# A change to a kernel

A Trainium2 kernel in Tile. Each change is traced through the code before it is run; then its result is given, and at the end why.

## The inputs

From the reference program:

~~~python
kernel_name = 'mk_cond_resid_d1_seqx_r4_586c96'
~~~

The reference program's inputs, by name, type and shape:

~~~text
x: float32 [128, 64, 1024]
cond_512: float32 [128, 128]
L0_cond_weights: float32 [4, 64, 64, 3]
L0_cond_biases: float32 [4, 64]
L0_cond_mod_w: float32 [4, 64, 128]
L0_cond_mod_b: float32 [4, 64]
~~~

## The kernel

This version passes the check below.

~~~python
from contextlib import ExitStack
import concourse.bass as bass
import concourse.tile as tile
from concourse import mybir
from concourse._compat import with_exitstack
F32 = mybir.dt.float32
AF = mybir.ActivationFunctionType
ALU = mybir.AluOpType
PSUM = bass.MemoryType.PSUM
NL = 4
C = 64
K = 3
EPS = 1e-8
SCALE = 1.0 / float((C * K**2) ** 0.5)
BLUR2 = [x / 32.0 for x in (1.0, 6.0, 15.0, 20.0, 15.0, 6.0, 1.0)]
@with_exitstack
def kernel_body(
    ctx: ExitStack,
    tc: tile.TileContext,
    x: bass.AP,
    x_ends: bass.AP,
    params_s: bass.AP,
    params_io: bass.AP,
    params_oi: bass.AP,
    out: bass.AP,
    out_ends: bass.AP,
):
    nc = tc.nc
    NP, P, NXC = x.shape
    B = 2 * NP
    NQ = B // 4
    HB = B // 2
    NT = 9
    T, Bo = slice(0, C), slice(C, P)
    HALF = (T, Bo)
    nc_v, nc_a, nc_g = nc.vector, nc.scalar, nc.gpsimd
    ctx.enter_context(tc.manual_schedule())
    const = ctx.enter_context(tc.tile_pool(name="const", bufs=1))
    setup = ctx.enter_context(tc.tile_pool(name="setup", bufs=2))
    wd_pool = ctx.enter_context(tc.tile_pool(name="wd_pool", bufs=4))
    s_pool = ctx.enter_context(tc.tile_pool(name="s_pool", bufs=4))
    r_pool = ctx.enter_context(tc.tile_pool(name="r_pool", bufs=4))
    wf_pool = ctx.enter_context(tc.tile_pool(name="wf_pool", bufs=3))
    tpool = ctx.enter_context(tc.tile_pool(name="tpool", bufs=4))
    mpool = ctx.enter_context(tc.tile_pool(name="mpool", bufs=2))
    gpool = ctx.enter_context(tc.tile_pool(name="gpool", bufs=2))
    opool = ctx.enter_context(tc.tile_pool(name="opool", bufs=4))
    ps_conv = ctx.enter_context(tc.tile_pool(name="ps_conv", bufs=2, space=PSUM))
    ps_w = ctx.enter_context(tc.tile_pool(name="ps_w", bufs=1, space=PSUM))
    ps_y = ctx.enter_context(tc.tile_pool(name="ps_y", bufs=1, space=PSUM))
    NM = NL * C
    par_s = const.tile([P, NM + B + 2 * NL], F32, name="par_s")
    par_io = const.tile([P, (NL + 1) * K * C], F32, name="par_io")
    par_oi = const.tile([P, NL * K * C + C], F32, name="par_oi")
    nc.sync.dma_start(par_s, params_s)
    nc.scalar.dma_start(par_io[T], params_io)
    nc.sync.dma_start(par_io[Bo], params_io)
    for rows in HALF:
        nc.sync.dma_start(par_oi[rows], params_oi)
    mwT = par_s[:, :NM].rearrange("s (l c) -> s l c", l=NL)
    styT = par_s[:, NM : NM + B]
    mb = par_s[:, NM + B : NM + B + NL]
    bb = par_s[:, NM + B + NL :]
    wio = par_io[:, : NL * K * C].rearrange("i (l k o) -> i l k o", l=NL, k=K)
    w1r = par_io[:, NL * K * C :].rearrange("i (k o) -> i k o", k=K)
    woi = par_oi[:, : NL * K * C].rearrange("o (l k i) -> o l k i", l=NL, k=K)
    idn = par_oi[:, NL * K * C :]
    NX = 4
    PL = NXC // 3
    Xs = [const.tile([P, NXC], F32, name=f"X{i}") for i in range(NX)]
    def load(p, planes=slice(0, 3)):
        if p < NP:
            at = slice(planes.start * PL, planes.stop * PL)
            nc.sync.dma_start(Xs[p % NX][:, at], x[p, :, at])
    one = const.tile([P, 1], F32, name="one")
    eps = const.tile([P, 1], F32, name="eps")
    Z = const.tile([P, 512], F32, name="Z")
    E = const.tile([P, NT, C], F32, name="E")
    w1s = const.tile([P, K + 1, K, C], F32, name="w1s")
    nc_v.memset(one, 1.0)
    nc_v.memset(Z, 0.0)
    nc_v.memset(eps, EPS)
    nc_a.activation(one, one, AF.Sqrt)
    for p in range(NX):
        load(p)
    Xe = const.tile([P, B, 8], F32, name="Xe")
    def unit(pool, name):
        if pool is ps_w:
            return [pool.tile([P, 512], F32, tag=f"u{r}", name=f"{name}_{r}") for r in range(2)]
        t = pool.tile([P, 2, 512], F32, tag="u", name=name)
        return [t[:, r, :] for r in range(2)]
    NB = 170
    Y = ps_y.tile([P, 2, 512], F32, name="Y")
    Y2 = {}
    def y_bank(p, s):
        return Y2[p][s] if p in Y2 else Y[:, s]
    def zeros_to_y(sets, n, p=0):
        for i in range(sets):
            rows = HALF[i % 2]
            for cols in HALF:
                nc.tensor.matmul(
                    y_bank(p, i % 2)[cols, :n], Z[rows, :C], Z[rows, :n], start=True, stop=True
                )
    sc, ssq, var, dm, nw = (
        const.tile([P, NL, B], F32, name=n) for n in ("sc", "ssq", "var", "dm", "nw")
    )
    wsq = const.tile([P, NL, K, C], F32, name="wsq")
    q2 = const.tile([P, NL, C], F32, name="q2")
    mbs = const.tile([P, NL], F32, name="mbs")
    def by_layer(ps, bs):
        n = bs.stop - bs.start
        return ps[:, : NL * n].rearrange("c (l b) -> c l b", l=NL)
    def mod_matmul(bs, ps):
        for l in range(NL):
            for cols in HALF:
                nc.tensor.matmul(
                    by_layer(ps, bs)[cols, l], mwT[:, l], styT[:, bs], start=True, stop=True
                )
    def mod_scale(bs, src, of=None):
        of = of or bs
        m = mbs[:, :, None].to_broadcast([P, NL, bs.stop - bs.start])
        src = by_layer(src, of)[:, :, bs.start - of.start : bs.stop - of.start]
        nc_v.scalar_tensor_tensor(sc[:, :, bs], src, SCALE, m, op0=ALU.mult, op1=ALU.add)
        nc_v.tensor_mul(ssq[:, :, bs], sc[:, :, bs], sc[:, :, bs])
    def var_matmul(bs, ps):
        for l in range(NL):
            for cols in HALF:
                nc.tensor.matmul(
                    by_layer(ps, bs)[cols, l], q2[T, l, :], ssq[T, l, bs], start=True, stop=True
                )
    def var_root(bs, src):
        nc_a.activation(nw[:, :, bs], by_layer(src, bs), AF.Sqrt, bias=eps)
        nc_v.tensor_scalar(var[:, :, bs], by_layer(src, bs), EPS, None, op0=ALU.add)
    def var_inverse(bs, ls=slice(0, NL)):
        nc_v.reciprocal(dm[:, ls, bs], nw[:, ls, bs])
    d2 = const.tile([P, 16], F32, name="d2")
    n2 = const.tile([P, 16], F32, name="n2")
    def newton(v, y, n):
        nc_v.tensor_mul(n, y, v)
        nc_v.scalar_tensor_tensor(n, n, -0.5, y, op0=ALU.mult, op1=ALU.mult)
        nc_v.scalar_tensor_tensor(y, n, 1.5, y, op0=ALU.add, op1=ALU.mult)
    def first_inverse(bs):
        nc_v.reciprocal(d2, nw[:, 2, bs])
        newton(var[:, 2, bs], d2, n2)
    def var_newton(bs, ls=slice(0, NL)):
        newton(var[:, ls, bs], dm[:, ls, bs], nw[:, ls, bs])
    ALT, ODD, DOWN = slice(0, 4, 2), slice(1, 4, 2), (slice(3, 4), slice(1, 2))
    tA, tB, tC, t0, t02, t3 = (
        const.tile([P, NQ, 2], F32, name=n) for n in ("tA", "tB", "tC", "t0", "t02", "t3")
    )
    def table(eng, t, bs, upper, lower, src, mul):
        qs = slice(bs.start // 4, bs.stop // 4)
        for rows, sel in ((T, upper), (Bo, lower)):
            sel = sel if isinstance(sel, tuple) else (sel,)
            n = 2 // len(sel)
            for i, s in enumerate(sel):
                v = src.rearrange("c (q s) -> c q s", s=4)[rows, :, s]
                dst = t[rows, qs, n * i : n * (i + 1)]
                if isinstance(mul, float):
                    eng.tensor_scalar_mul(dst, v, mul)
                else:
                    m = mul.rearrange("c (q s) -> c q s", s=4)[rows, :, s]
                    eng.tensor_mul(dst, v, m)
    def table_A(bs, d):
        table(nc_v, tA, bs, slice(0, 4, 3), slice(1, 3), sc[:, 3, bs], d)
    def table_B(bs):
        table(nc_g, tB, bs, ALT, DOWN, sc[:, 2, bs], sc[:, 1, bs])
    def table_0(bs):
        table(nc_g, t0, bs, ALT, ODD, sc[:, 0, bs], 1.0)
    def table_02(bs):
        table(nc_g, t02, bs, ALT, ODD, sc[:, 0, bs], -2.0)
    def table_C(bs):
        table(nc_g, tC, bs, slice(0, 2), slice(2, 4), dm[:, 1, bs], dm[:, 0, bs])
    def table_3(bs):
        table(nc_g, t3, bs, ALT, ODD, dm[:, 3, bs], var[:, 3, bs])
    def blur_scale():
        for i in range(K + 1):
            nc_a.activation(w1s[:, i], w1r, AF.Copy, scale=BLUR2[i])
    def blur_matmul(ps):
        for b in range(len(BLUR2)):
            w = w1s[:, min(b, len(BLUR2) - 1 - b)]
            for r, rows in enumerate(HALF):
                both = b % 2 == r
                src = w[rows, 0::2] if both else w[rows, 1]
                at = (b if both else b + 1) // 2
                for cols in HALF:
                    nc.tensor.matmul(
                        ps[r][cols, C * at : C * (at + 1 + both)],
                        idn[rows],
                        src,
                        start=(b == 0),
                        stop=(b == len(BLUR2) - 1),
                        skip_group_check=True,
                    )
    def blur_copy(ps, engs):
        for r, (i, j) in enumerate(((0, 5), (5, NT))):
            dst, src = E[:, i:j].rearrange("c e i -> c (e i)"), ps[r][:, : (j - i) * C]
            if engs[r] is nc_a:
                nc_a.copy(dst, src)
            else:
                engs[r].tensor_copy(dst, src)
    w3 = wio[:, 3]
    Wq = {}
    chain = {}
    def scaled_copy(eng, dst, src, f):
        if eng is nc_a:
            nc_a.activation(dst, src, AF.Copy, scale=f)
        else:
            eng.tensor_scalar(dst, src, f, None, op0=ALU.mult)
    def scale3(q, engs=(nc_a, nc_a)):
        wd = []
        for j in range(2):
            t = wd_pool.tile([P, K * C], F32, tag="wd", name=f"wd{q}_{j}")
            scaled_copy(
                engs[j], t, w3.rearrange("c k o -> c (k o)"), tA[:, q, j : j + 1]
            )
            wd.append(t)
        chain[q] = wd
    def stage1(q, pool=None, engs=(nc_a, nc_a), between=None):
        wd = chain[q]
        ps = unit(pool or ps_w, f"psS{q}")
        for k in range(K):
            for r, rows in enumerate(HALF):
                for c, cols in enumerate(HALF):
                    src = wd[c if r == 0 else 1 - c]
                    nc.tensor.matmul(
                        ps[r][cols, k * C : (k + K) * C],
                        woi[rows, 2, k, :],
                        src[rows, :],
                        start=(k == 0),
                        stop=(k == K - 1),
                        skip_group_check=True,
                    )
        if between:
            between()
        st = []
        for r in range(2):
            t = s_pool.tile([P, 5, C], F32, tag="S", name=f"S{q}_{r}")
            scaled_copy(
                engs[r], t.rearrange("c a o -> c (a o)"), ps[r][:, : 5 * C], tB[:, q, r : r + 1]
            )
            st.append(t)
        chain[q] = st
        return ps
    def stage2(q, pool=None, engs=(nc_a, nc_a), between=None):
        st = chain[q]
        ps = unit(pool or ps_w, f"psR{q}")
        for n, e in enumerate((-2, -1, 0, 1, 2, 3, 4, 5, 6)):
            if e % 2 == 0:
                a, lo, m = slice(0, 5, 2), e // 2 + 1, 3
            else:
                a, lo, m = slice(1, 4, 2), (e + 3) // 2, 2
            for r, rows in enumerate(HALF):
                for c, cols in enumerate(HALF):
                    src = st[c if r == 0 else 1 - c]
                    nc.tensor.matmul(
                        ps[r][cols, lo * C : (lo + m) * C],
                        E[rows, e // 2 + 1 + (e % 2) * 5, :],
                        src[rows, a, :],
                        start=(n == 0),
                        stop=(n == 8),
                        skip_group_check=True,
                    )
        if between:
            between()
        rt = []
        for r in range(2):
            t = r_pool.tile([P, 7, C], F32, tag="R", name=f"R{q}_{r}")
            scaled_copy(
                engs[r], t.rearrange("c t o -> c (t o)"), ps[r][:, : 7 * C], tC[:, q, r : r + 1]
            )
            rt.append(t)
        chain[q] = rt
        return ps
    def stage3(q, part, pool=None, engs=(nc_a, nc_a)):
        rt = chain[q]
        ps = unit(pool or ps_w, f"psW{q}_{part}")
        if part == 0:
            Wq[q] = (
                wf_pool.tile([P, 2, NT, C], F32, tag="Wf", name=f"Wf{q}"),
                wf_pool.tile([P, 3, 2, K, C], F32, tag="H", name=f"H{q}"),
            )
        W = Wq[q][0]
        t_lo, t_hi = ((0, 5), (5, 9))[part]
        order = (0, 1, 2) if part == 0 else (2, 1, 0)
        for k in order:
            lo, hi = max(t_lo, k), min(t_hi, 7 + k)
            for r, rows in enumerate(HALF):
                for c, cols in enumerate(HALF):
                    nc.tensor.matmul(
                        ps[r][cols, (lo - t_lo) * C : (hi - t_lo) * C],
                        woi[rows, 0, k, :],
                        rt[c][rows, lo - k : hi - k, :],
                        start=(k == order[0]),
                        stop=(k == order[-1]),
                        skip_group_check=True,
                    )
        for r in range(2):
            one, two = t0[:, q, r : r + 1], t02[:, q, r : r + 1]
            p3 = ps[r][:, : 6 * C].rearrange("c (g t o) -> c g t o", g=2, t=K)
            if part == 0:
                w3_ = W[:, r, :6, :].rearrange("c (g t) o -> c g t o", t=K)
                scaled_copy(engs[r], w3_[:, :, :2], p3[:, :, :2], one)
                scaled_copy(engs[r], W[:, r, 2, :], ps[r][:, 2 * C : 3 * C], two)
            else:
                scaled_copy(engs[r], W[:, r, 5:9:3, :], p3[:, :, 0], two)
                scaled_copy(
                    engs[r],
                    W[:, r, 6:8, :].rearrange("c t o -> c (t o)"),
                    ps[r][:, C : 3 * C],
                    one,
                )
        return ps
    def residual(q):
        W = Wq[q][0]
        for r in range(2):
            v = W[:, r, 4, :]
            nc_v.scalar_tensor_tensor(v, idn, t3[:, q, r : r + 1], v, op0=ALU.mult, op1=ALU.add)
    def combine(q):
        W, H_ = Wq[q]
        chain.pop(q)
        a, b, c = (W[:, :, i::K, :] for i in range(K))
        h1, h2, h3 = (H_[:, i] for i in range(3))
        nc_v.scalar_tensor_tensor(h2, c, -0.5, a, op0=ALU.mult, op1=ALU.add)
        residual(q)
        nc_v.scalar_tensor_tensor(h3, c, -1.5, h2, op0=ALU.mult, op1=ALU.add)
        nc_v.tensor_add(h1, h2, b)
        nc_v.tensor_sub(h2, h2, b)
        nc_v.scalar_tensor_tensor(h3, b, 2.0, h3, op0=ALU.mult, op1=ALU.add)
    NJ = 2 * NB + 2
    HO = 3 * NB
    Ts = {}
    Gs = {}
    part = {}
    SLOT = {0: 0, 4: 1, 1: 2, 2: 3, 3: 4}
    def plane(buf, i, first=0, n=NJ):
        if i == 3:
            i, first = 0, first + 1
        at = PL * (2 - i) + first
        return buf[:, at : at + n]
    def pre1(p, eng=nc_g):
        if p >= NP:
            return
        X = Xs[p % NX]
        Ts[p] = t = tpool.tile([P, 5, PL], F32, tag="T", name=f"T{p}")
        Gs[p] = g = gpool.tile([P, 3 * PL], F32, tag="G", name=f"G{p}")
        nc_v.scalar_tensor_tensor(
            g[:, PL:], X[:, : 2 * PL], 0.5, X[:, PL:], op0=ALU.mult, op1=ALU.subtract
        )
        nc_v.scalar_tensor_tensor(
            plane(g, 2), plane(X, 3), 0.5, plane(X, 2), op0=ALU.mult, op1=ALU.subtract
        )
        load(p + NX, slice(0, 1))
        eng.tensor_add(t[:, 2, :NJ], plane(g, 2), plane(g, 1))
        eng.tensor_sub(t[:, 3, :NJ], plane(g, 2), plane(g, 1))
    def pre2a(p, eng=nc_v):
        if p < NP:
            X, t = Xs[p % NX], Ts[p]
            eng.tensor_sub(t[:, 4, :NJ], plane(X, 3), plane(X, 1))
            load(p + NX, slice(1, 3))
    def pre2b(p):
        if p >= NP:
            return
        t, g = Ts[p], Gs.pop(p)
        a, b = plane(g, 2), plane(g, 0)
        both = lambda v, step: bass.AP(v.tensor, v.offset, [list(v.ap[0]), [step, 2], [1, NJ]])
        nc_v.tensor_sub(t[:, 0:2, :NJ], both(a, PL), both(b, 1))
    def pre2(p):
        pre2a(p)
        pre2b(p)
    def product(p, m, ps):
        W, H_ = Wq[p // 2]
        r0 = p % 2
        for g in range(3):
            for s, rows in enumerate(HALF):
                for h, cols in enumerate(HALF):
                    if m in (0, 4):
                        w = W[rows, r0, K * g + m // 2, :]
                    else:
                        w = H_[rows, m - 1, r0, g, :]
                    j = NB * h + g
                    nc.tensor.matmul(
                        ps[s][cols],
                        w,
                        Ts[p][rows, SLOT[m], j : j + NB],
                        start=(g == 0 and m not in (0, 4)),
                        stop=(g == 2),
                        skip_group_check=True,
                    )
    def m_tile(tag, p, shape=(2, NB)):
        return mpool.tile([P, *shape], F32, tag=tag, name=f"{tag}_{p}")
    def convA12(p):
        if p >= NP:
            return
        ps = ps_conv.tile([P, 2, 512], F32, tag="u", name=f"psA{p}")
        m = [ps[:, :, i * NB : (i + 1) * NB] for i in range(3)]
        product(p, 1, [m[0][:, s] for s in range(2)])
        product(p, 2, [m[1][:, s] for s in range(2)])
        part[p] = m
        if p == NP - 1:
            m1_copy(p)
    def m1_copy(p):
        m1s[p] = m_tile("m1", p)
        nc_a.activation(m1s[p], part[p][0], AF.Copy, scale=-1.0)
    m1s = {}
    def convA3(p):
        if p >= NP:
            return
        m = part[p]
        product(p, 3, [m[2][:, s] for s in range(2)])
        if p not in m1s:
            m1_copy(p)
        m1 = m1s.pop(p)
        m3 = m_tile("m3", p, (2, 2, NB))
        nc_a.activation(m3[:, :, 0, :], m[2], AF.Copy, scale=1.0 / 6.0)
        nc_a.activation(m3[:, :, 1, :], m[2], AF.Copy, scale=4.0 / 6.0)
        part[p] = (m1, m[1], m3)
    def seed1(p):
        if p >= NP:
            return
        m1, m2, m3 = part.pop(p)
        u, v = m_tile("u", p), m_tile("v", p)
        nc_v.scalar_tensor_tensor(u, m2, -1.0 / 3.0, m1, op0=ALU.mult, op1=ALU.add)
        nc_v.scalar_tensor_tensor(v, m2, 1.0 / 3.0, m1, op0=ALU.mult, op1=ALU.add)
        part[p] = m3, u, v
    def seed2(p):
        if p >= NP:
            return
        m3, u, v = part.pop(p)
        uu = u[:, :, None, :].to_broadcast([P, 2, 2, NB])
        blocks = lambda y: y[..., : 2 * NB].rearrange("c s (i j) -> c s i j", i=2)
        y1 = slice(2 * NB, 3 * NB)
        if p in Y2:
            ys = [(y_bank(p, s)[:, None, :], slice(s, s + 1)) for s in range(2)]
        else:
            ys = [(Y, slice(0, 2))]
        for y, k in ys:
            nc_v.tensor_add(blocks(y), uu[:, k], m3[:, k])
        for y, k in ys:
            nc_v.scalar_tensor_tensor(
                y[..., y1], m3[:, k, 0, :], 2.0, v[:, k], op0=ALU.mult, op1=ALU.add
            )
    def seed(p):
        seed1(p)
        seed2(p)
    os = {}
    def convB(p, between=None):
        product(p, 0, [y_bank(p, s)[:, :NB] for s in range(2)])
        if between:
            between()
        product(p, 4, [y_bank(p, s)[:, NB : 2 * NB] for s in range(2)])
        Ts.pop(p)
        os[p] = opool.tile([P, 2, HO], F32, tag="o", name=f"o{p}")
    def output(p, s, eng=nc_a, parts=((0, 3),)):
        b = 2 * p + s
        d3, add = dm[:, 3, b : b + 1], oc[:, b : b + 1]
        for i, j in parts:
            dst = os[p][:, s, i * NB : j * NB]
            src = y_bank(p, s)[:, i * NB : j * NB]
            if eng is nc_a:
                nc_a.activation(dst, src, AF.Identity, bias=add, scale=d3)
            else:
                eng.tensor_scalar(dst, src, d3, add, op0=ALU.mult, op1=ALU.add)
    def store(p, s):
        nc.sync.dma_start(out[p, :, s], os[p][:, s])
    raw = [const.tile([P, 2, 512], F32, name=f"raw{i}") for i in range(2)]
    turn = [0]
    def slot(matmuls, *ns):
        ps = unit(ps_w, "psE")
        matmuls(ps)
        turn[0] ^= 1
        r = raw[turn[0]]
        for i, n in enumerate(ns):
            nc_a.copy(r[:, i, :n], ps[i][:, :n])
    def last(i, n, j):
        return raw[turn[0]][:, i, : n * j].rearrange("c (b j) -> c b j", j=j)
    a1, b1s, c0f, c2f, Da, oc = (
        const.tile([P, B], F32, name=n) for n in ("a1", "b1s", "c0f", "c2f", "Da", "oc")
    )
    wsum = const.tile([P, 3, C], F32, name="wsum")
    cc = [const.tile([P, B], F32, name=f"cc{l}") for l in range(2)]
    def weight_sums():
        for i, w in enumerate((woi[:, 1], wio[:, 2], wio[:, 3])):
            nc_g.tensor_add(wsum[:, i, :], w[:, 0, :], w[:, 1, :])
            nc_g.tensor_add(wsum[:, i, :], wsum[:, i, :], w[:, 2, :])
    def vector_a1(bs):
        nc_g.tensor_mul(a1[:, bs], sc[:, 2, bs], sc[:, 1, bs])
    def vector_Da(bs):
        nc_g.tensor_mul(Da[:, bs], sc[:, 3, bs], dm[:, 2, bs])
    def with_bias(dst, v, l, bs):
        n = bs.stop - bs.start
        nc_g.tensor_mul(dst[:, bs], v[:, bs], bb[:, l : l + 1].to_broadcast([P, n]))
    def vector_c0(bs):
        with_bias(c0f, dm[:, 1], 0, bs)
    def vector_b1(bs):
        with_bias(b1s, sc[:, 2], 1, bs)
    def vector_c2(bs):
        with_bias(c2f, sc[:, 3], 2, bs)
    def const_matmul(l, bs, ps):
        src = c0f if l == 0 else cc[l - 1]
        for cols in HALF:
            nc.tensor.matmul(
                ps[cols, : bs.stop - bs.start], wsum[T, l, :], src[T, bs], start=True, stop=True
            )
    def const_of(l, bs):
        n = bs.stop - bs.start
        at = 2 * NB + 4 + l * n
        return Y[:, 0, at : at + n]
    def const_first(l, bs):
        src = c0f if l == 0 else cc[l - 1]
        for cols in HALF:
            nc.tensor.matmul(
                const_of(l, bs)[cols],
                wsum[T, l, :],
                src[T, bs],
                start=False,
                stop=True,
                skip_group_check=True,
            )
    def const_rest(l, bs, src):
        src = src[:, : bs.stop - bs.start]
        if l == 2:
            nc_v.tensor_mul(oc[:, bs], src, dm[:, 3, bs])
            nc_v.tensor_scalar(oc[:, bs], oc[:, bs], bb[:, 3:4], None, op0=ALU.add)
        else:
            add, f = ((b1s, 2.0), (c2f, 1.0))[l]
            nc_v.tensor_mul(cc[l][:, bs], src, (a1, Da)[l][:, bs])
            nc_v.scalar_tensor_tensor(
                cc[l][:, bs], add[:, bs], f, cc[l][:, bs], op0=ALU.mult, op1=ALU.add
            )
    Xm = const.tile([P, B, 8], F32, name="Xm")
    Xs0 = [Xm[:, :HB], Xm[:, HB:]]
    a0, c0, a2, c2 = (const.tile([P, HB], F32, name=n) for n in ("a0", "c0", "a2", "c2"))
    g1 = const.tile([P, 6, C], F32, name="g1")
    g3 = const.tile([P, 6, C], F32, name="g3")
    Ye = [const.tile([P, HB, 8], F32, name=f"Ye{s}") for s in range(2)]
    Ue = [const.tile([P, HB, 11], F32, name=f"Ue{s}") for s in range(2)]
    Ve = [const.tile([P, HB, 12], F32, name=f"Ve{s}") for s in range(2)]
    Oe = const.tile([P, B, 3], F32, name="Oe")
    def zeros():
        for t in Ye:
            nc_g.memset(t[:, :, 0:1], 0.0)
            nc_g.memset(t[:, :, 7:8], 0.0)
        for t in Ue:
            nc_g.memset(t[:, :, 0:1], 0.0)
            nc_g.memset(t[:, :, 10:11], 0.0)
        for t in Ve:
            nc_g.memset(t[:, :, 0:2], 0.0)
            nc_g.memset(t[:, :, 10:12], 0.0)
        nc_g.memset(g1, 0.0)
        nc_g.memset(g3, 0.0)
    def spread(t, n):
        return t[:, :, None].to_broadcast([P, t.shape[1], n])
    def blurred(g, src, k1, k3, part):
        for b, f in list(enumerate((k1, k3, k3, k1)))[2 * part : 2 * part + 2]:
            dst = g[:, b : b + K, :]
            nc_v.scalar_tensor_tensor(dst, src, f, dst, op0=ALU.mult, op1=ALU.add)
    def setup_x(h):
        bs = slice(h * HB, (h + 1) * HB)
        nc_v.tensor_tensor(Xm[:, bs], Xe[:, bs], spread(sc[:, 0, bs], 8), op=ALU.mult)
    def setup0():
        for rows, bs in ((T, slice(0, HB)), (Bo, slice(HB, B))):
            nc_v.tensor_mul(a0[rows], dm[rows, 1, bs], dm[rows, 0, bs])
            nc_v.tensor_copy(c0[rows], c0f[rows, bs])
    def setup1(part):
        blurred(g1, woi[:, 1], 0.25, 0.75, part)
    def setup2(part):
        blurred(g3, wio[:, 3], 0.125, 0.375, part)
    def setup3():
        for rows, bs in ((T, slice(0, HB)), (Bo, slice(HB, B))):
            nc_v.tensor_copy(a2[rows], Da[rows, bs])
            nc_v.tensor_copy(c2[rows], c2f[rows, bs])
    def ends_matmul(ps, n, taps, weight, moving):
        for i in range(taps):
            for r, rows in enumerate(HALF):
                for c, cols in enumerate(HALF):
                    nc.tensor.matmul(
                        ps[r][cols, : HB * n].rearrange("c (b j) -> c b j", j=n),
                        weight(i, r, c)[rows],
                        moving(i, r, c)[rows],
                        start=(i == 0),
                        stop=(i == taps - 1),
                    )
    def ends0(ps):
        ends_matmul(
            ps, 6, K, lambda i, r, c: wio[:, 0, i, :], lambda i, r, c: Xs0[c][:, :, i : i + 6]
        )
    def scaled(dst, s, n, a, c):
        nc_v.tensor_tensor(dst, last(s, HB, n), spread(a, n), op=ALU.mult)
        nc_v.tensor_tensor(dst, dst, spread(c, n), op=ALU.add)
    def rest0(s):
        scaled(Ye[s][:, :, 1:7], s, 6, a0, c0)
    def ends1(part):
        n = 5 - part
        def weight(i, r, c):
            return g1[:, 2 * i + (part if c == 0 else 1 - part), :]
        def moving(i, r, c):
            col = 2 - i + (c + part if c else 0)
            return Ye[c][:, :, col : col + n]
        return lambda ps: ends_matmul(ps, n, K, weight, moving)
    def rest1(part):
        n = 5 - part
        for h in range(2):
            bs = slice(h * HB, (h + 1) * HB)
            dst = Ue[h][:, :, 1 + part : 10 : 2]
            nc_v.tensor_tensor(dst, last(h, HB, n), spread(a1[:, bs], n), op=ALU.mult)
    def rest1_bias(h):
        bs = slice(h * HB, (h + 1) * HB)
        dst = Ue[h][:, :, 1:10]
        nc_v.scalar_tensor_tensor(
            dst, spread(b1s[:, bs], 9), 2.0, dst, op0=ALU.mult, op1=ALU.add
        )
        for rows, col in ((T, 1), (Bo, 9)):
            dst = Ue[h][rows, :, col]
            nc_v.scalar_tensor_tensor(
                dst, b1s[rows, bs], -0.25, dst, op0=ALU.mult, op1=ALU.add
            )
    def ends2(ps):
        ends_matmul(
            ps,
            8,
            K,
            lambda i, r, c: wio[:, 2, i, :],
            lambda i, r, c: Ue[c][:, :, i + r : i + r + 8],
        )
    def rest2(s):
        scaled(Ve[s][:, :, 2:10], s, 8, a2, c2)
    def ends3(ps):
        ends_matmul(
            ps,
            3,
            6,
            lambda i, r, c: g3[:, i, :],
            lambda i, r, c: Ve[c][:, :, i + 2 * c : i + 2 * c + 5 : 2],
        )
    def rest3():
        for h in range(2):
            bs = slice(h * HB, (h + 1) * HB)
            nc_v.tensor_tensor(Oe[:, bs], last(h, HB, 3), spread(dm[:, 3, bs], 3), op=ALU.mult)
    def rest3_bias():
        for rows, xs in ((T, slice(1, 4)), (Bo, slice(4, 7))):
            nc_v.scalar_tensor_tensor(
                Oe[rows], Oe[rows], bb[rows, 3:4], Xe[rows, :, xs], op0=ALU.add, op1=ALU.add
            )
        nc.sync.dma_start(out_ends, Oe.rearrange("c b j -> c (b j)"))
    PART = slice(0, 16), slice(16, 32), slice(32, B)
    pm = [unit(ps_conv, f"psM{i}") for i in range(2)]
    BOTH = nc_a, nc_v
    LATER = slice(PART[0].stop, B)
    Y2["fill"] = unit(ps_w, "psF")
    n_later = NL * (B - PART[0].stop)
    zeros_to_y(2, 512)
    nc_v.tensor_scalar_mul(mbs, mb, SCALE)
    mod_matmul(PART[0], pm[0][0])
    nc_a.activation(wsq[T, :2], wio[T, :2], AF.Square)
    nc_v.tensor_mul(wsq[T, 2:], wio[T, 2:], wio[T, 2:])
    blur_scale()
    zeros_to_y(4, 256)
    mod_scale(PART[0], pm[0][0])
    nc_v.tensor_add(q2[T], wsq[T, :, 0, :], wsq[T, :, 1, :])
    nc_v.tensor_add(q2[T], q2[T], wsq[T, :, 2, :])
    for table_of in (table_B, table_0, table_02):
        table_of(PART[0])
    var_matmul(PART[0], pm[0][1])
    var_root(PART[0], pm[0][1])
    psB = [Y[:, r] for r in range(2)]
    blur_matmul(psB)
    mod_matmul(LATER, pm[1][0])
    zeros_to_y(2, 256, "fill")
    weight_sums()
    first_inverse(PART[0])
    table_A(PART[0], d2)
    scale3(0, BOTH)
    blur_copy(psB, BOTH)
    stage1(0, None, BOTH)
    scale3(1)
    nc_a.copy(raw[0][:, 0, :n_later], pm[1][0][:, :n_later])
    var_inverse(PART[0])
    var_newton(PART[0])
    for of in (table_C, vector_c0, table_3, vector_a1, vector_Da, vector_b1, vector_c2):
        of(PART[0])
    scale3(2)
    zeros_to_y(2, 256)
    pre1(0, nc_v)
    mod_scale(PART[1], raw[0][:, 0], LATER)
    for of in (table_B, vector_a1, table_0, table_02, vector_b1, vector_c2):
        of(PART[1])
    stage2(0, None, BOTH)
    pre2a(0)
    zeros_to_y(2, 512)
    const_first(0, PART[0])
    const_rest(0, PART[0], const_of(0, PART[0]))
    stage3(0, 0, None, BOTH)
    var_matmul(PART[1], pm[1][1])
    stage1(1, ps_conv)
    const_first(1, PART[0])
    const_rest(1, PART[0], const_of(1, PART[0]))
    var_root(PART[1], pm[1][1])
    pre2b(0)
    stage3(0, 1, None, BOTH)
    stage1(2, ps_conv)
    const_first(2, PART[0])
    combine(0)
    const_rest(2, PART[0], const_of(2, PART[0]))
    stage2(1, ps_conv)
    convA12(0)
    convA3(0)
    pre1(1, nc_v)
    pre2a(1)
    stage3(1, 0)
    scale3(3)
    seed(0)
    pre1(2)
    convA12(1)
    stage3(1, 1)
    convA3(1)
    combine(1)
    pre2a(2)
    seed1(1)
    pre2b(1)
    pre1(3)
    REST = PART[2]
    n, n1 = (bs.stop - bs.start for bs in (REST, PART[1]))
    def var_and_constant(ps):
        var_matmul(REST, ps[0])
        const_matmul(0, PART[1], ps[1])
    SLOTS = {
        1: (var_and_constant, NL * n, n1),
        2: (lambda ps: const_matmul(1, PART[1], ps[0]), n1),
        3: (lambda ps: const_matmul(2, PART[1], ps[0]), n1),
        5: (lambda ps: const_matmul(0, REST, ps[0]), n),
        6: (lambda ps: const_matmul(1, REST, ps[0]), n),
        7: (lambda ps: const_matmul(2, REST, ps[0]), n),
        9: (ends0, HB * 6, HB * 6),
        12: (ends1(0), HB * 5, HB * 5),
        14: (ends1(1), HB * 4, HB * 4),
        19: (ends2, HB * 8, HB * 8),
        24: (ends3, HB * 3, HB * 3),
    }
    def after(side):
        return raw[turn[0]][:, side, :]
    def layers(i, j):
        return REST, slice(i, j)
    EXTRA = {
        (0, 1): lambda: mod_scale(REST, raw[0][:, 0], LATER),
        (1, 0): lambda: (table_B(REST), vector_a1(REST)),
        (1, 1): lambda: (var_root(REST, after(0)), const_rest(0, PART[1], after(1))),
        (2, 0): lambda: (var_inverse(*layers(2, 3)), table_0(REST), vector_b1(REST)),
        (2, 1): lambda: (const_rest(1, PART[1], after(0)), var_newton(*layers(2, 3))),
        (3, 0): lambda: (table_A(REST, dm[:, 2, REST]), table_02(REST), vector_c2(REST)),
        (3, 1): lambda: (const_rest(2, PART[1], after(0)), var_inverse(*layers(1, 2))),
        (4, 0): lambda: (var_inverse(*layers(0, 1)), vector_Da(REST)),
        (4, 1): lambda: (var_newton(*layers(0, 2)), table_C(REST), vector_c0(REST)),
        (5, 0): lambda: var_inverse(*layers(3, 4)),
        (5, 1): lambda: (
            const_rest(0, REST, after(0)),
            var_newton(*layers(3, 4)),
            table_3(REST),
        ),
        (6, 0): lambda: setup_x(0),
        (6, 1): lambda: const_rest(1, REST, after(0)),
        (7, 0): lambda: setup_x(1),
        (7, 1): lambda: const_rest(2, REST, after(0)),
        (8, 0): setup0,
        (9, 0): setup3,
        (9, 1): lambda: rest0(0),
        (10, 0): lambda: rest0(1),
        (10, 1): lambda: setup1(0),
        (11, 0): lambda: setup1(1),
        (12, 1): lambda: rest1(0),
        (14, 1): lambda: rest1(1),
        (15, 0): lambda: rest1_bias(0),
        (16, 0): lambda: rest1_bias(1),
        (17, 0): lambda: setup2(0),
        (17, 1): lambda: setup2(1),
        (19, 1): lambda: rest2(0),
        (20, 0): lambda: rest2(1),
        (24, 1): rest3,
        (25, 0): rest3_bias,
    }
    for q in range(NQ):
        p = 2 * q
        c, s = q + 2, q + 3
        if q == 1:
            nc.sync.dma_start(Xe, x_ends)
            zeros()
        if c < NQ:
            stage2(c)
        convB(p)
        output(p, 0)
        if c < NQ:
            stage3(c, 0)
        if q == NQ - 1:
            seed2(p + 1)
        output(p, 1, nc_a if q < NQ - 1 else nc_v)
        if q == NQ - 1:
            store(p, 0)
            store(p, 1)
            convB(p + 1)
            for i in (2, 0, 1):
                for r, eng in enumerate(BOTH):
                    output(p + 1, r, eng, ((i, i + 1),))
            for i in range(2):
                store(p + 1, i)
            break
        convA12(p + 2)
        if q:
            if q < NQ - 2:
                pre2(p + 3)
            store(p, 0)
            pre1(p + 4)
            store(p, 1)
            seed(p + 1)
            if q == NQ - 2:
                pre2(p + 3)
        else:
            store(p, 0)
            store(p, 1)
            seed2(p + 1)
            var_inverse(PART[1])
            var_newton(PART[1])
            table_A(PART[1], dm[:, 2, PART[1]])
            for of in (table_C, vector_c0, table_3, vector_Da):
                of(PART[1])
            pre2(p + 3)
            pre2b(p + 2)
            pre1(p + 4)
        EXTRA.get((q, 0), lambda: None)()
        if c < NQ:
            stage3(c, 1)
        convA3(p + 2)
        if q == NQ - 2:
            convA12(p + 3)
            convA3(p + 3)
        side = SLOTS.get(q)
        convB(p + 1, (lambda: slot(*side)) if side else None)
        if q == NQ - 2:
            seed(p + 2)
            seed1(p + 3)
        output(p + 1, 0)
        output(p + 1, 1, nc_a if q < NQ - 2 else nc_v)
        if c == NQ - 1:
            banks = unit(ps_w, "Y2")
            Y2[p + 2] = Y2[p + 4] = banks
            zeros_to_y(2, 2 * NB, p + 2)
        pre2(p + 4)
        store(p + 1, 0)
        pre1(p + 5)
        store(p + 1, 1)
        if q < NQ - 2:
            seed(p + 2)
        if s < NQ:
            stage1(s)
        if s + 1 < NQ:
            scale3(s + 1)
        if c < NQ:
                combine(c)
        EXTRA.get((q, 1), lambda: None)()
        if q < NQ - 2:
            convA12(p + 3)
            convA3(p + 3)
def kernel(x, cond_512, L0_cond_weights, L0_cond_biases, L0_cond_mod_w, L0_cond_mod_b):
    import numpy as np
    import concourse.bacc as bacc
    from concourse.bass_utils import run_bass_kernel_spmd
    x, cond, wts, bs, mw, mb = (
        np.asarray(a)
        for a in (x, cond_512, L0_cond_weights, L0_cond_biases, L0_cond_mod_w, L0_cond_mod_b)
    )
    B, _, L = x.shape
    zero = np.zeros_like(x[:, :, :1])
    ends = np.stack(
        [np.concatenate(e, 2) for e in ((zero, x[:, :, :7]), (x[:, :, L - 7 :], zero))]
    )
    NBL = 170
    PL = 2 * NBL + 4
    pad = np.pad(x, ((0, 0), (0, 0), (1, 3 * PL - 1 - L)))
    planes = pad.reshape(B, C, PL, 3).transpose(0, 1, 3, 2)[:, :, ::-1]
    twice = lambda a: np.concatenate([a, a], 0)
    flat = lambda a: a.reshape(C, -1)
    mod = mw.transpose(2, 0, 1)
    ins = {
        "x": planes.reshape(B // 2, 2 * C, 3 * PL),
        "x_ends": ends.transpose(0, 2, 1, 3).reshape(2 * C, -1, 8),
        "params_s": np.concatenate(
            [
                mod.reshape(mod.shape[0], -1),
                cond.T,
                twice(mb.T),
                twice(bs.T),
            ],
            1,
        ),
        "params_io": np.concatenate(
            [
                flat(wts.transpose(2, 0, 3, 1)),
                flat(wts[1].transpose(1, 2, 0)[:, ::-1]),
            ],
            1,
        ),
        "params_oi": np.concatenate(
            [flat(wts.transpose(1, 0, 3, 2)), np.eye(C, dtype=np.float32)], 1
        ),
    }
    nc = bacc.Bacc("TRN2", target_bir_lowering=False, num_devices=1)
    arrays, args = {}, []
    for name, a in ins.items():
        a = np.ascontiguousarray(a)
        arrays[f"in_{name}"] = a
        args.append(
            nc.dram_tensor(f"in_{name}", a.shape, mybir.dt.from_np(a.dtype), kind="ExternalInput").ap()
        )
    for i, shape in enumerate(([B // 2, 2 * C, 2, 3 * NBL], [2 * C, B * 3])):
        args.append(nc.dram_tensor(f"out_{i}", shape, F32, kind="ExternalOutput").ap())
    with tile.TileContext(nc) as tc:
        kernel_body(tc, *args)
    r = run_bass_kernel_spmd(nc, [arrays], core_ids=[0])
    rows, sides = (np.asarray(r.results[0][f"out_{i}"]) for i in range(2))
    rows = rows.reshape(B // 2, 2, C, 2, 3, NBL)[:, :, :, :, [0, 2, 1]]
    rows = rows.transpose(0, 3, 2, 1, 5, 4).reshape(B, C, 6 * NBL)
    sides = sides.reshape(2, C, B, 3).transpose(0, 2, 1, 3)
    return np.concatenate([sides[0], rows[:, :, : L - 6], sides[1]], 2)
~~~

## The check

Each version is built for the chip and then run in the instruction-level simulator with its race detector on. The run must end, and the outputs must be finite and agree with the reference within bounds. A version can fail by a data race, a semaphore race, a deadlock, NaN or inf, wrong values, a read of memory that it has not written, or a refusal by the build. The simulator fills memory that was never written with NaN and refuses most reads of bytes that still belong to an earlier tile. Tile gives a tile its slot at its first write; tiles of one tag take their slots in the order in which the code first writes them, while other ready work may be reordered; a deadlock over slots is found when the kernel is built. The race detector takes semaphore waits and drains, with what follows from them, as order. Queue order serves between TensorE's matmuls and transposes, except in the row-tile case below; on another engine it does not order a compute instruction's write after an earlier compute instruction's read, whatever the distance. It also counts as data races, when nothing orders them, two engines on one PSUM bank and 32-partition quadrant, reads included; two matmuls from different row tiles of one tiling mode into one bank and quadrant; and two Pool instructions in which different Q7 cores both read or both write the same 16 partitions, the cores being counted from each operand's start partition. A wait on an engine's compute instruction covers its earlier compute instructions. Most reads of SBUF or PSUM bytes last written under another tensor's name are refused, padding included.

## Change 1, to the kernel above

~~~diff
--- before.py
+++ after.py
@@ -351,8 +351,12 @@
             plane(g, 2), plane(X, 3), 0.5, plane(X, 2), op0=ALU.mult, op1=ALU.subtract
         )
         load(p + NX, slice(0, 1))
-        eng.tensor_add(t[:, 2, :NJ], plane(g, 2), plane(g, 1))
-        eng.tensor_sub(t[:, 3, :NJ], plane(g, 2), plane(g, 1))
+        def rest(eng):
+            eng.tensor_add(t[:, 2, :NJ], plane(g, 2), plane(g, 1))
+            eng.tensor_sub(t[:, 3, :NJ], plane(g, 2), plane(g, 1))
+        if eng is None:
+            return rest
+        rest(eng)
     def pre2a(p, eng=nc_v):
         if p < NP:
             X, t = Xs[p % NX], Ts[p]
@@ -397,49 +401,39 @@
         product(p, 1, [m[0][:, s] for s in range(2)])
         product(p, 2, [m[1][:, s] for s in range(2)])
         part[p] = m
-        if p == NP - 1:
-            m1_copy(p)
+        m1_copy(p)
     def m1_copy(p):
-        m1s[p] = m_tile("m1", p)
-        nc_a.activation(m1s[p], part[p][0], AF.Copy, scale=-1.0)
-    m1s = {}
+        m = part[p]
+        m1 = m_tile("m1", p)
+        nc_a.activation(m1, m[0], AF.Copy, scale=-1.0)
+        part[p] = (m1, *m[1:])
     def convA3(p):
-        if p >= NP:
-            return
-        m = part[p]
-        product(p, 3, [m[2][:, s] for s in range(2)])
-        if p not in m1s:
-            m1_copy(p)
-        m1 = m1s.pop(p)
-        m3 = m_tile("m3", p, (2, 2, NB))
-        nc_a.activation(m3[:, :, 0, :], m[2], AF.Copy, scale=1.0 / 6.0)
-        nc_a.activation(m3[:, :, 1, :], m[2], AF.Copy, scale=4.0 / 6.0)
-        part[p] = (m1, m[1], m3)
+        if p < NP:
+            m3 = part[p][2]
+            product(p, 3, [m3[:, s] for s in range(2)])
+    y1s = {}
+    def sum_of(out, x, f, y):
+        nc_v.scalar_tensor_tensor(out, x, f, y, op0=ALU.mult, op1=ALU.add)
     def seed1(p):
         if p >= NP:
             return
         m1, m2, m3 = part.pop(p)
         u, v = m_tile("u", p), m_tile("v", p)
-        nc_v.scalar_tensor_tensor(u, m2, -1.0 / 3.0, m1, op0=ALU.mult, op1=ALU.add)
-        nc_v.scalar_tensor_tensor(v, m2, 1.0 / 3.0, m1, op0=ALU.mult, op1=ALU.add)
-        part[p] = m3, u, v
+        y1s[p] = m_tile("y1", p)
+        sum_of(u, m2, -1.0 / 3.0, m1)
+        sum_of(v, m2, 1.0 / 3.0, m1)
+        sum_of(y1s[p], m3, 2.0 / 6.0, v)
+        part[p] = m3, u
     def seed2(p):
         if p >= NP:
             return
-        m3, u, v = part.pop(p)
-        uu = u[:, :, None, :].to_broadcast([P, 2, 2, NB])
-        blocks = lambda y: y[..., : 2 * NB].rearrange("c s (i j) -> c s i j", i=2)
-        y1 = slice(2 * NB, 3 * NB)
-        if p in Y2:
-            ys = [(y_bank(p, s)[:, None, :], slice(s, s + 1)) for s in range(2)]
-        else:
-            ys = [(Y, slice(0, 2))]
-        for y, k in ys:
-            nc_v.tensor_add(blocks(y), uu[:, k], m3[:, k])
-        for y, k in ys:
-            nc_v.scalar_tensor_tensor(
-                y[..., y1], m3[:, k, 0, :], 2.0, v[:, k], op0=ALU.mult, op1=ALU.add
-            )
+        m3, u = part.pop(p)
+        banks = [(slice(s, s + 1), y_bank(p, s)[:, None]) for s in range(2)]
+        if p not in Y2:
+            banks = [(slice(0, 2), Y)]
+        for i, f in enumerate((1.0 / 6.0, 4.0 / 6.0)):
+            for k, y in banks:
+                sum_of(y[..., i * NB : (i + 1) * NB], m3[:, k], f, u[:, k])
     def seed(p):
         seed1(p)
         seed2(p)
@@ -451,12 +445,12 @@
         product(p, 4, [y_bank(p, s)[:, NB : 2 * NB] for s in range(2)])
         Ts.pop(p)
         os[p] = opool.tile([P, 2, HO], F32, tag="o", name=f"o{p}")
-    def output(p, s, eng=nc_a, parts=((0, 3),)):
+    def output(p, s, eng=nc_a, parts=((0, 2), (2, 3))):
         b = 2 * p + s
         d3, add = dm[:, 3, b : b + 1], oc[:, b : b + 1]
         for i, j in parts:
             dst = os[p][:, s, i * NB : j * NB]
-            src = y_bank(p, s)[:, i * NB : j * NB]
+            src = y1s[p][:, s] if i == 2 else y_bank(p, s)[:, i * NB : j * NB]
             if eng is nc_a:
                 nc_a.activation(dst, src, AF.Identity, bias=add, scale=d3)
             else:
@@ -647,7 +641,6 @@
     pm = [unit(ps_conv, f"psM{i}") for i in range(2)]
     BOTH = nc_a, nc_v
     LATER = slice(PART[0].stop, B)
-    Y2["fill"] = unit(ps_w, "psF")
     n_later = NL * (B - PART[0].stop)
     zeros_to_y(2, 512)
     nc_v.tensor_scalar_mul(mbs, mb, SCALE)
@@ -665,22 +658,20 @@
     var_root(PART[0], pm[0][1])
     psB = [Y[:, r] for r in range(2)]
     blur_matmul(psB)
-    mod_matmul(LATER, pm[1][0])
-    zeros_to_y(2, 256, "fill")
     weight_sums()
     first_inverse(PART[0])
     table_A(PART[0], d2)
     scale3(0, BOTH)
     blur_copy(psB, BOTH)
-    stage1(0, None, BOTH)
-    scale3(1)
-    nc_a.copy(raw[0][:, 0, :n_later], pm[1][0][:, :n_later])
     var_inverse(PART[0])
     var_newton(PART[0])
     for of in (table_C, vector_c0, table_3, vector_a1, vector_Da, vector_b1, vector_c2):
         of(PART[0])
+    stage1(0, None, BOTH)
+    mod_matmul(LATER, pm[1][0])
+    scale3(1)
+    nc_a.copy(raw[0][:, 0, :n_later], pm[1][0][:, :n_later])
     scale3(2)
-    zeros_to_y(2, 256)
     pre1(0, nc_v)
     mod_scale(PART[1], raw[0][:, 0], LATER)
     for of in (table_B, vector_a1, table_0, table_02, vector_b1, vector_c2):
@@ -690,6 +681,7 @@
     zeros_to_y(2, 512)
     const_first(0, PART[0])
     const_rest(0, PART[0], const_of(0, PART[0]))
+    rest_of_1 = pre1(1, None)
     stage3(0, 0, None, BOTH)
     var_matmul(PART[1], pm[1][1])
     stage1(1, ps_conv)
@@ -697,6 +689,7 @@
     const_rest(1, PART[0], const_of(1, PART[0]))
     var_root(PART[1], pm[1][1])
     pre2b(0)
+    rest_of_1(nc_v)
     stage3(0, 1, None, BOTH)
     stage1(2, ps_conv)
     const_first(2, PART[0])
@@ -705,28 +698,33 @@
     stage2(1, ps_conv)
     convA12(0)
     convA3(0)
-    pre1(1, nc_v)
     pre2a(1)
+    pre1(2)
     stage3(1, 0)
     scale3(3)
     seed(0)
-    pre1(2)
+    pre2b(1)
     convA12(1)
     stage3(1, 1)
     convA3(1)
     combine(1)
     pre2a(2)
+    pre1(3)
     seed1(1)
-    pre2b(1)
-    pre1(3)
+    pre2b(2)
+    var_inverse(PART[1])
+    var_newton(PART[1])
+    table_A(PART[1], dm[:, 2, PART[1]])
+    for of in (table_C, vector_c0, table_3, vector_Da):
+        of(PART[1])
     REST = PART[2]
     n, n1 = (bs.stop - bs.start for bs in (REST, PART[1]))
     def var_and_constant(ps):
         var_matmul(REST, ps[0])
-        const_matmul(0, PART[1], ps[1])
+        const_matmul(1, PART[1], ps[1])
     SLOTS = {
-        1: (var_and_constant, NL * n, n1),
-        2: (lambda ps: const_matmul(1, PART[1], ps[0]), n1),
+        1: (lambda ps: const_matmul(0, PART[1], ps[0]), n1),
+        2: (var_and_constant, NL * n, n1),
         3: (lambda ps: const_matmul(2, PART[1], ps[0]), n1),
         5: (lambda ps: const_matmul(0, REST, ps[0]), n),
         6: (lambda ps: const_matmul(1, REST, ps[0]), n),
@@ -742,22 +740,24 @@
     def layers(i, j):
         return REST, slice(i, j)
     EXTRA = {
-        (0, 1): lambda: mod_scale(REST, raw[0][:, 0], LATER),
-        (1, 0): lambda: (table_B(REST), vector_a1(REST)),
-        (1, 1): lambda: (var_root(REST, after(0)), const_rest(0, PART[1], after(1))),
-        (2, 0): lambda: (var_inverse(*layers(2, 3)), table_0(REST), vector_b1(REST)),
-        (2, 1): lambda: (const_rest(1, PART[1], after(0)), var_newton(*layers(2, 3))),
-        (3, 0): lambda: (table_A(REST, dm[:, 2, REST]), table_02(REST), vector_c2(REST)),
-        (3, 1): lambda: (const_rest(2, PART[1], after(0)), var_inverse(*layers(1, 2))),
-        (4, 0): lambda: (var_inverse(*layers(0, 1)), vector_Da(REST)),
-        (4, 1): lambda: (var_newton(*layers(0, 2)), table_C(REST), vector_c0(REST)),
-        (5, 0): lambda: var_inverse(*layers(3, 4)),
-        (5, 1): lambda: (
-            const_rest(0, REST, after(0)),
-            var_newton(*layers(3, 4)),
-            table_3(REST),
+        (1, 1): lambda: (
+            mod_scale(REST, raw[0][:, 0], LATER),
+            const_rest(0, PART[1], after(0)),
         ),
-        (6, 0): lambda: setup_x(0),
+        (2, 0): lambda: (table_B(REST), vector_a1(REST)),
+        (2, 1): lambda: (var_root(REST, after(0)), const_rest(1, PART[1], after(1))),
+        (3, 0): lambda: (var_inverse(*layers(2, 3)), table_0(REST), vector_b1(REST)),
+        (3, 1): lambda: (const_rest(2, PART[1], after(0)), var_newton(*layers(2, 3))),
+        (4, 0): lambda: (
+            table_A(REST, dm[:, 2, REST]),
+            var_inverse(*layers(1, 2)),
+            table_02(REST),
+            vector_c2(REST),
+        ),
+        (4, 1): lambda: (var_inverse(*layers(0, 1)), vector_Da(REST)),
+        (5, 0): lambda: (var_newton(*layers(0, 2)), table_C(REST), vector_c0(REST)),
+        (5, 1): lambda: (const_rest(0, REST, after(0)), var_inverse(*layers(3, 4))),
+        (6, 0): lambda: (var_newton(*layers(3, 4)), table_3(REST), setup_x(0)),
         (6, 1): lambda: const_rest(1, REST, after(0)),
         (7, 0): lambda: setup_x(1),
         (7, 1): lambda: const_rest(2, REST, after(0)),
@@ -817,14 +817,8 @@
             store(p, 0)
             store(p, 1)
             seed2(p + 1)
-            var_inverse(PART[1])
-            var_newton(PART[1])
-            table_A(PART[1], dm[:, 2, PART[1]])
-            for of in (table_C, vector_c0, table_3, vector_Da):
-                of(PART[1])
             pre2(p + 3)
-            pre2b(p + 2)
-            pre1(p + 4)
+            pre1(p + 4, nc_v)
         EXTRA.get((q, 0), lambda: None)()
         if c < NQ:
             stage3(c, 1)
@@ -843,10 +837,11 @@
             banks = unit(ps_w, "Y2")
             Y2[p + 2] = Y2[p + 4] = banks
             zeros_to_y(2, 2 * NB, p + 2)
-        pre2(p + 4)
-        store(p + 1, 0)
-        pre1(p + 5)
-        store(p + 1, 1)
+        if q:
+            pre2(p + 4)
+            store(p + 1, 0)
+            pre1(p + 5)
+            store(p + 1, 1)
         if q < NQ - 2:
             seed(p + 2)
         if s < NQ:
@@ -855,6 +850,11 @@
             scale3(s + 1)
         if c < NQ:
                 combine(c)
+        if q == 0:
+            store(p + 1, 0)
+            store(p + 1, 1)
+            pre2(p + 4)
+            pre1(p + 5, nc_v)
         EXTRA.get((q, 1), lambda: None)()
         if q < NQ - 2:
             convA12(p + 3)
~~~

### Trace

1. Hunks in order.
 - `pre1`: with `eng=None` it returns a closure holding the two T-plane ops (tags T, G).
 - `convA12`/`convA3`: m1 is copied for every p; the `m3` SBUF tile is gone, so m2 and m3 stay in psA (`ps_conv`, tag u).
 - `seed1`: new tile `y1`, tag "y1", `mpool` bufs=2. `seed2` writes only Y blocks 0 and 1.
 - `output`: parts (0,2) and (2,3); block 2 is read from `y1s[p]`.
 - Setup: "fill" and two zero fillers removed; `stage1(0)`, `mod_matmul(LATER)`, `pre1(1)`, `pre2b(1)`, `pre2b(2)` and the PART[1] inverse work moved.
 - SLOTS/EXTRA: REST work shifted by about one trip, const/var slots exchanged.
 - Loop: q=0 order of `pre2`, `pre1`, stores changed.

2. Algebra. Block 0 was u + m3/6, block 1 u + 4·m3/6, block 2 v + 2·m3/6. Now `(1.0 / 6.0, 4.0 / 6.0)` gives the first two and `sum_of(y1s[p], m3, 2.0 / 6.0, v)` the third. `convB` only accumulates into [:NB] and [NB:2*NB], so block 2 needs no PSUM. Values agree.

3. Operand legality. Every `sum_of` has one PSUM input (m2 or m3) and one SBUF input (m1, u or v). The PSUM page forbids only two PSUM tensor inputs, and all are F32. Shapes: `m3[:, k]` is [128,2,170] or [128,1,170], matching `Y[..., 0:170]` and `y_bank(p, s)[:, None]` at [128,1,512] sliced. Legal.

4. Is m1 harmed by the later start in `product(p, 3)`? The `first_mm` clears bits of the bank, not data, as the PSUM page says; m1 and m2 are complete groups. The ACT copy and the TensorE write share a bank across engines, which Tile orders. Data stands.

5. has_written for `convB`. After `blur_matmul(psB)` the kept `zeros_to_y(2, 512)` sets all columns of both banks before `const_first` and `seed(0)`; the later Y2 banks get `zeros_to_y(2, 2 * NB, p + 2)`, covering columns 0..339, all that is now used there. The removed fillers were overwritten by this one.

6. ps_conv slots, since psA now lives until `seed2`. pm0, pm1, psS1, psS2, psR1, psA0, psA1. `stage1(1, ps_conv)` follows pm0's last use; `stage1(2, ps_conv)` follows `var_root(PART[1], pm[1][1])`. psA1 replaces psS2 or psR1, already read. q=0: `convA12(2)` takes psA0's slot, freed by `seed(0)`; `seed2(1)` and `seed(2)` precede `convA12(3)`. q=1: psA4 needs psA2, read by `seed(2)` in q=0; `seed(3)` precedes `convA12(5)`. At q=NQ-2, psA(p+2) replaces psA(p), psA(p+3) replaces psA(p+1) after `seed(p+1)`. No cycle here.

7. T and G slots. `pre1(1, None)` takes the second G; `pre1(2)` comes after `pre2b(0)`; `pre1(3)` after `pre2b(1)`; q=0's `pre1(4, nc_v)` after `pre2b(2)` and `convB(0)`; `pre1(5, nc_v)` after `pre2(3)` and `convB(1)`. `rest_of_1(nc_v)` writes T1 planes 2 and 3 before `convA12(1)` reads them. G0 and T0 similarly precede `convA12(0)`.

8. Deferred REST work. REST begins at q=8. `scale3(8)` is called at q=4 after `table_A(REST...)` in (4,0); `stage1(8)` at q=5 uses tB from (2,0); `stage2(8)` at q=6 uses tC from (5,0); `stage3(8)` uses t0 and t02 from (3,0) and (4,0); `combine(8)` uses t3 from (6,0). oc(REST) is finished in (7,1), before `output(16)`. `mod_scale(REST, raw[0]...)` in (1,1): the q=1 slot toggles `turn` to raw[1], so raw[0] still holds the LATER product; q=2 overwrites it afterward. The q=2 slot uses ssq(REST) and cc[0] from (1,1). PART[1]: `scale3(4)` in q=0 finds tA already built.

9. Does tag "y1" with two slots suffice? Ordinary trips: y1(0) and y1(1) are written before the loop; q=0 runs `output(0,*)` and `output(1,*)` before `seed(2)`. Middle trip q=3, p=6: `seed(7)` needs y1(5), last read at q=2; `seed(8)` at the end needs y1(6), read by `output(6,*)` above it. Fine.

10. Trip q=NQ-2. On entry y1(p) and possibly y1(p-1) occupy slots. `seed(p + 1)` takes y1(p-1)'s slot. Then, straight after `convB(p+1, ...)`, the lines are `seed(p + 2)` and `seed1(p + 3)`, and only below them `output(p + 1, 0)` and `output(p + 1, 1, nc_a if q < NQ - 2 else nc_v)`. y1(p+2) takes y1(p)'s slot, freed by `output(p,*)`. y1(p+3) needs y1(p+1)'s slot, whose readers are exactly those two later `output` calls. Formerly this early `seed1` was harmless: u and v of p+1 were already consumed by `seed2(p + 1)`.

11. Can that be resolved? y1(p+3)'s write is on VectorE; the last readers of y1(p+1) are ScalarE's part (2,3) of s=0 and VectorE's part (2,3) of s=1, the latter behind the write in code order. In that order VectorE waits for a slot that only its own later instruction frees. If the scheduler were to pull `output(p + 1, 1, nc_v)` ahead, the circle would open, because that output does not depend on y1(p+3). But the body enters `tc.manual_schedule()`, and the pool uses in steps 6 and 7 all place the last read ahead of the reuse. What `manual_schedule` allows is not printed; its name points to code order.

12. Remaining: the SBUF total falls (m3 took 5440 bytes over two slots, y1 takes 2720). The last trip's `output(p + 1, r, eng, ((2, 3),))` reads y1(p+3), written in step 10.

13. Weighing: all else closes. The slot cycle over "y1" at q=NQ-2 would be met at build time, ahead of any run. It depends on written order being kept, which the manual schedule suggests; if reordering were allowed, the version would likely pass. The forecast is a deadlock found by the build.

Verdict before the run: it deadlocks (chance of passing: 23 in 100).

### Result

The version deadlocked.

~~~text
DeadlockException: Deadlock detected!
Tile y1_63_9607 (needed by I-9610, InstTensorScalarPtr from kernel.py::416) is waiting for a slot of tag 'y1' of pool 'mpool' (bufs=2); all of that tag's slots are held by y1_61_9511, y1_62_9597.
If the tiles on a line above must be live at the same time, raise bufs= for their tag or give some of them another tag.
  line 915, in kernel: with tile.TileContext(nc) as tc:
~~~

## Trying a fix

Step 10 found this fault. In the message `y1_63` is y1(p+3), `y1_61` is y1(p+1) and `y1_62` is y1(p+2), at p = 60. The repair needs both `output(p + 1, ...)` calls ahead of `seed1(p + 3)`; a new tag would spend more SBUF.

~~~diff
--- before.py
+++ after.py
@@ -831,7 +831,8 @@
         if q == NQ - 2:
             seed(p + 2)
-            seed1(p + 3)
         output(p + 1, 0)
         output(p + 1, 1, nc_a if q < NQ - 2 else nc_v)
+        if q == NQ - 2:
+            seed1(p + 3)
         if c == NQ - 1:
             banks = unit(ps_w, "Y2")
~~~

The last reads of `y1_61` now stand before the first write of `y1_63`, and `y1_62` still takes the slot that `output(p, ...)` frees. The inputs of the moved `seed1` are ready and its results are first used in the last trip. No count or space total grows. The remaining risk is a race or a wrong value elsewhere in the change that the build failure hid; the recount of the moved REST work shows none. Chance of passing: 82 in 100.

The patched version passed the check.

The run confirms that the patched order builds and passes; the patched version was not run on a chip. The patch cures the fault. It puts the whole of `seed1(p + 3)` below both outputs of p+1 in trip q = NQ - 2, although of its three writes only `sum_of(y1s[p], m3, 2.0 / 6.0, v)` takes a "y1" slot. The try's "needs both `output(p + 1, ...)` calls ahead" is too strong: a third "y1" slot, or a tag of its own for y1(NP-1), would free the write too, for more SBUF. Without either, of the two outputs only VectorE's part (2, 3), that of `output(p + 1, 1, ...)`, has to stand ahead of that one write: ScalarE's part (2, 3) also reads `y1s[p + 1]`, but is not in VectorE's order behind the write.

## Why change 1 failed

The deciding rule has two parts: a tile takes its slot at its first write, as the stated check says, and under `tc.manual_schedule()` VectorE keeps its written order. A write whose slot is freed only by instructions that themselves come later in the kept order can never start.

In the earlier passing kernel the same `seed1(p + 3)` stood above the same outputs, but these read `y_bank`, not a tile of `mpool`, and `seed2(p + 1)` had already consumed u and v.

On a chip. The build stops while the instructions are being ordered, so no program exists and nothing reaches a chip.

The trace in hindsight. The forecast before the first run was right, and step 10 decided it.

Step 5 is false in "The removed fillers were overwritten by this one": of the two removed calls, `zeros_to_y(2, 256, "fill")` wrote the `ps_w` banks of `Y2["fill"]`, not Y; only the other wrote Y. The slip changes nothing, since neither result was read.

Step 11 leaned on the name of `manual_schedule`, whose effect is not printed. The failing run settles that doubt: VectorE's `output(p + 1, 1, ...)` was not pulled ahead. The patched version passed with the rest of the change in place, which agrees with step 13's "all else closes". Step 12's sizes recount: 2 × 2720 = 5440 for m3 and 2 × 1360 = 2720 for y1.

To carry over. When a value is given a rotating pool tile, or when the writes or reads of such a tile are moved, list for each trip, the special last ones included, which tiles of that tag still have readers below the next first write. The count has to stay below `bufs`, unless the schedule can bring those readers forward.
